# A change to a kernel

A Trainium2 kernel in raw Bass. Each change is traced through the code before it is run; then its result is given, and at the end why.

## The inputs

From the reference program:

~~~python
kernel_name = 'mk_flamingo_gated_d1_seqx_r4_fb8cf6'
~~~

The reference program's inputs, by name, type and shape:

~~~text
x: float32 [16, 256, 512]
ctx_2048: float32 [16, 256, 512]
g_xattn: float32 [1]
g_ffn: float32 [1]
L0_xattn_ssm_kernel: float32 [32, 512]
L0_xattn_D: float32 [32]
L0_ffn_conv_w: float32 [512, 2]
L0_ffn_Wq: float32 [512, 256]
L0_ffn_Wk: float32 [512, 256]
L0_ffn_Wv: float32 [512, 512]
L0_ffn_Wg: float32 [512, 512]
L0_ffn_router_w: float32 [16, 32, 2]
L0_ffn_Wout: float32 [512, 512]
~~~

## The kernel

This version passes the check below. Parts that the changes do not touch are left out, as marked.

~~~python
from contextlib import ExitStack
import numpy as np
import concourse.bass as bass
from concourse import mybir
ALU = mybir.AluOpType
ACT = mybir.ActivationFunctionType
F32 = mybir.dt.float32
F32R = mybir.dt.float32r
AX_X = mybir.AxisListType.X
AX_XY = mybir.AxisListType.XY
P = 128
EPS = 1e-5
C_ID, C_MASK, C_RANK, C_COS, C_SIN, C_COLS = 0, 128, 256, 384, 400, 416
C_ANTI, C_CENTRE, C_IND, C_END = 416, 544, 672, 676
def view(ap, dims):
    return bass.AP(tensor=ap.tensor, offset=ap.offset, ap=[ap.ap[0]] + dims)
def can_wait(value):
    return not isinstance(value, int) or value > 0
def flamingo_gated_layer(nc, x, ctx_t, g_xattn, g_ffn, ssm_kernel, ssm_D, conv_w, Wq, Wk, Wv_t, Wg,
                         router_w, Wout, consts, out):
    NB, ROWS, L = x.shape
    HD = NB // 2
    NH = ROWS // HD
    CH = L // P
    RH, HDV, RATIO = router_w.shape
    DK = Wq.shape[1]
    HDK = DK // RH
    DV = RH * HDV
# ... lines 29 to 31 left out
    HALF = HD // 2 * NB
# ... lines 33 to 36 left out
    G0 = V0 + DV
    PROJ = G0 + DV
# ... lines 39 to 41 left out
    with ExitStack() as stack:
# ... lines 43 to 50 left out
        const = sb("const", C_COLS)
        w_all_p = parts("w_all", CH, PROJ)
        w_out_p = parts("w_out", CH, L)
        w_conv = sb("w_conv", CH, 2)
        gates = sb("gates", 2)
        d_tap = sb("d_tap", 1)
        minus_half = sb("minus_half", RH)
# ... lines 58 to 72 left out
        toep = stack.enter_context(nc.sbuf_tensor("toep", [P, 2, 2, L], F32R))
        z_terms = sb("z_terms", CH, 8 * ROW)
        x2 = sb("x2", 4, L)
# ... lines 76 to 87 left out
        ratio = sb("ratio", RH)
        eps_w = sb("eps_w", RH)
        o_var = sb("o_var", RH)
        o_ve = sb("o_ve", RH)
        o_rstd = sb("o_rstd", RH)
        setup = ExitStack()
        taps = setup_sb("taps", P + L)
        taps_p = setup.enter_context(nc.sbuf_tensor("taps_p", [P, 2, P + L], F32R))
# ... lines 96 to 98 left out
        router_h = setup_sb("router_h", CH, P // HDV)
        wv_t = setup_sb("wv_t", CH, L)
        w_qk = setup_sb("w_qk", CH, 2 * DK)
        w_g = setup_sb("w_g", CH, DV)
        w_out = setup_sb("w_out", CH, L)
        setup.close()
        toep_raw = z_terms[:, CH - 1, 0:L]
        anti = z_terms[:, CH - 1, L:L + P]
        d_first = z_terms[:, CH - 1, L + P:L + P + 1]
        y_raw = sb("y_raw", CH, P)
        z_sum = y_raw
        yT_p = parts("yT", CH, P)
        qk_sb = sb("qk_sb", 2 * RH, HDK)
        rot_a = sb("rot_a", 2 * RH, HDK)
        rot_b = sb("rot_b", 2 * RH, HDK)
        v_sb = sb("v_sb", DV)
        gate_sb = sb("gate_sb", DV)
        qke = sb("qke", 2 * RH, HDK, RATIO)
        qeT = sb("qeT", CH, P)
        keT = sb("keT", CH, P)
        out_sb = sb("out_sb", 2, L)
        gated = sb("gated", DV)
        oT = sb("oT", CH, P)
        o_sq = sb("o_sq", RH, HDV)
        gatedT_p = parts("gatedT", CH, P)
        att = sb("att", CH, CH, P)
        bank = [stack.enter_context(nc.psum_tensor(f"bank{i}", [P, 512], F32)) for i in range(8)]
        ident = const[:, C_ID:C_ID + P]
        mask = const[:, C_MASK:C_MASK + P]
        rank = const[:, C_RANK:C_RANK + P]
# ... lines 129 to 133 left out
        s_stored = [sem(f"s_stored{i}") for i in range(2)]
# ... lines 135 to 144 left out
        gatedT_ps, zT_ps, out_ps, logit_ps, q_ps, v_ps, g_ps, cnt_ps = (
            sem(n) for n in ("gatedT_ps", "zT_ps", "out_ps", "logit_ps", "q_ps", "v_ps", "g_ps", "cnt_ps"))
        conv_ps = [sem(f"conv_ps{i}") for i in range(CH)]
        qeT_ps, keT_ps, qT_ps, xo_ps, oT_ps, o_ps = (
            sem(n) for n in ("qeT_ps", "keT_ps", "qT_ps", "xo_ps", "oT_ps", "o_ps"))
        attn_ps = [sem(f"attn_ps{i}") for i in range(CH)]
        gatedT_high, y_cur, y_ready, th_ready, qk_copied, v_copied, gate_ready = (
            sem(n) for n in ("gatedT_high", "y_cur", "y_ready", "th_ready", "qk_copied", "v_copied", "gate_ready"))
        qeT_sb, keT_sb, qx_ready, oT_sb, o_squared = (
            sem(n) for n in ("qeT_sb", "keT_sb", "qx_ready", "oT_sb", "o_squared"))
# ... lines 155 to 157 left out
        rot_prod, rot_ready, rstd1_ready, rstd2_ready, o_rstd_ready = (
            sem(n) for n in ("rot_prod", "rot_ready", "rstd1_ready", "rstd2_ready", "o_rstd_ready"))
        kv_ready = [sem(f"kv_ready{i}") for i in range(CH)]
        mul_done = [sem(f"mul_done{i}") for i in range(CH)]
        mask_done = [sem(f"mask_done{i}") for i in range(CH)]
        y_low, gatedT_ready = sem("y_low"), sem("gatedT_ready")
        sum_done = [sem(f"sum_done{i}") for i in range(CH)]
        (mul_last, y_conv, out_ready, ad_ready, u_ready, th1_ready, rth1_ready, ratio_ready, eps_ready,
         qke_ready, bn1_done, mv1_done, ve1_ready, nmr1_ready, qn_ready, x2_ready, bn2_done, mv2_done,
         ve2_ready, nmr2_ready, z_ready, o_summed, o_ve_ready, o_gated, gated_ready) = (
            sem(n) for n in ("mul_last", "y_conv", "out_ready", "ad_ready", "u_ready", "th1_ready", "rth1_ready",
                             "ratio_ready", "eps_ready", "qke_ready", "bn1_done", "mv1_done", "ve1_ready",
                             "nmr1_ready", "qn_ready", "x2_ready", "bn2_done", "mv2_done", "ve2_ready",
                             "nmr2_ready", "z_ready", "o_summed", "o_ve_ready", "o_gated", "gated_ready"))
        FIRST, LAST = -2, NH
        def run(eng, step):
            def peeled(h):
                step(h // 2, h % 2, h % 4, 0 <= h - 1, 0 <= h < NH, 0 <= h + 1 < NH, h + 2 < NH)
            for h in range(FIRST, LAST + 1):
                peeled(h)
        SCORE_BANKS = (2, 4, 5, 3)
        V_BANKS = (4, 5, 6, 3)
        PASSES = ((0, 0), (0, 1), (1, 0))
        block = stack.enter_context(nc.Block())
        @block.sync
        def _(eng):
# ... lines 184 to 186 left out
            eng.dma_start(toep_raw, bass.AP(tensor=first.tensor, offset=first.offset + 1, ap=[[1, P], [1, L]])
# ... lines 188 to 191 left out
            eng.dma_start(taps[0:NH, :], ssm_kernel).then_inc(s_taps_in, 16)
            eng.dma_start(d_tap[0:NH, :], ssm_D.rearrange("(h a) -> h a", a=1)).then_inc(s_taps_in, 16)
            eng.dma_start(kx[:, 1, :, :], ctx_t[1]).then_inc(s_kx[1], 16)
            eng.wait_ge(taps_ready, 2)
            eng.dma_start(taps_dram.ap(), taps_p[0:NH, :, :].bitcast(F32)).then_inc(s_taps_out, 16)
            eng.wait_ge(s_taps_out, 16)
            def toeplitz(p, h):
                src = taps_dram.ap()[h, 0, :]
                src = bass.AP(tensor=src.tensor, offset=src.offset + 1, ap=[[1, P], [P + L, 2], [1, L]])
                eng.dma_start(toep[:, p, :, :].bitcast(F32), src).then_inc(s_toep[p], 16)
            def step(t, p, q, tail, back, front, pre):
                h = 2 * t + p
                if pre:
# ... lines 205 to 207 left out
                    if can_wait(h + 1):
# ... lines 209 to 212 left out
                if not isinstance(h, int) or -1 <= h < NH - 3:
                    if can_wait(h + 2):
                        eng.wait_ge(kv_made[CH - 1], h + 2)
                    eng.dma_start(kx[:, 1 - p, :, :], ctx_t[h + 3]).then_inc(s_kx[1 - p], 16)
                if tail:
                    eng.wait_ge(out_ready, h)
                    eng.dma_start(og[h - 1], out_sb[:, 1 - p, :]).then_inc(s_stored[1 - p], 16)
            run(eng, step)
            for p in range(2):
                eng.wait_ge(s_stored[p], 16 * (NH // 2))
        @block.tensor
        def _(eng):
            def transpose4(dst, src, last):
                for c in range(CH):
                    ins = nc.tensor.transpose(dst[:, c * P:(c + 1) * P], src(c), ident)
                ins.then_inc(last, 1)
            def transpose_sums(h1):
                for c in range(CH):
                    eng.wait_ge(sum_done[c], h1 + 1)
                    ins = nc.tensor.transpose(bank[2][:, c * P:(c + 1) * P], z_sum[:, c, :], ident)
                ins.then_inc(xo_ps, 1)
            def conv(p, lc, h1):
                for mc in range(lc + 1):
                    if lc == mc:
                        eng.wait_ge(kv_ready[mc], h1 + 1)
                    for i, (a, b) in enumerate(PASSES):
                        ins = nc.tensor.matmul(bank[lc % 2][:, :], toep[:, 1 - p, a, (lc - mc) * P:(lc - mc + 1) * P],
                                               kv_p[b][:, 1 - p, mc, 0:FULL],
                                               start=(mc == 0 and i == 0), stop=(mc == lc and i == len(PASSES) - 1))
                        if mc == lc and i == len(PASSES) - 1:
                            ins.then_inc(conv_ps[lc], 1)
            def conv_last(p, h1):
                eng.wait_ge(kv_ready[CH - 1], h1 + 1)
                both = bank[2][:, :].rearrange("p (k n) -> p k n", k=2)
                for diag in range(CH):
                    taps_block = slice(diag * P, (diag + 1) * P)
# ... lines 249 to 251 left out
                    ins = nc.tensor.matmul(both[:, 0, diag * HALF:CH * HALF], toep[:, 1 - p, 1, taps_block],
                                           kv_pair[:, 0, 1 - p, 0:CH - diag, FULL:FULL + HALF],
                                           start=False, stop=(diag == CH - 1), skip_group_check=True)
                ins.then_inc(conv_last_ps, 1)
            def project(dst, src_p, w_p, c0, cols, done, low_ready, value, passes=range(len(PASSES))):
                for i in passes:
                    a, b = PASSES[i]
                    if a == 1:
                        eng.wait_ge(low_ready, value)
                    for c in range(CH):
                        ins = nc.tensor.matmul(dst[:, 0:cols], src_p[a][:, c, :], w_p[b][:, c, c0:c0 + cols],
                                               start=(i == 0 and c == 0), stop=(i == len(PASSES) - 1 and c == CH - 1))
                        if i == len(PASSES) - 1 and c == CH - 1:
                            ins.then_inc(done, 1)
            def prepare_logit_weights():
                eng.wait_ge(s_wv, 16)
                eng.wait_ge(router_step, 2)
                n = P // HDV
                for c in range(CH):
                    for d in range(CH):
                        ins = nc.tensor.matmul(bank[7][:, c * RH + d * n:c * RH + (d + 1) * n], wv_t[:, d, c * P:(c + 1) * P],
                                               router_h[:, d, :], start=True, stop=True)
                ins.then_inc(logit_w_ps, 1)
            def prepare_value_weights():
                for c in range(CH):
                    for d in range(CH):
                        ins = nc.tensor.matmul(bank[V_BANKS[c]][:, d * P:(d + 1) * P], wv_t[:, d, c * P:(c + 1) * P],
                                               prep[:, 0:P], start=True, stop=True)
                    ins.then_inc(v_w_ps, 1)
            eng.wait_ge(s_consts, 16)
            def step(t, p, q, tail, back, front, pre):
                h = 2 * t + p
                def attention_output():
# ... lines 285 to 287 left out
                    for c in range(CH):
                        for r in range(CH):
                            i = CH * c + r
                            ins = nc.tensor.matmul(bank[4][r * HDV:(r + 1) * HDV, c * P:(c + 1) * P],
                                                   v_sb[:, i * HDV:(i + 1) * HDV], att[:, r, c, :], start=True, stop=True)
                    ins.then_inc(oT_ps, 1)
# ... lines 294 to 300 stand in the diff
                    for c in range(CH):
                        for r in range(CH):
                            rows = slice(r * 32, r * 32 + 32)
                            ins = nc.tensor.matmul(bank[SCORE_BANKS[r]][:, c * P:(c + 1) * P], keT[rows, c, :],
# ... lines 305 to 310 stand in the diff
                        eng.wait_ge(keT_sb, h)
                    else:
                        eng.wait_ge(logit_low, 1)
                    transpose4(bank[7], lambda c: z[:, c * P:(c + 1) * P], zT_ps)
                if front:
# ... lines 316 to 321 left out
                    if can_wait(h + 1):
                        eng.wait_ge(mul_done[2], h + 1)
                    conv(p, 0, h + 1)
                    if can_wait(h + 1):
                        eng.wait_ge(mul_done[3], h + 1)
# ... lines 327 to 338 stand in the diff
                    elif can_wait(h + 1):
                        eng.wait_ge(x2_ready, h + 1)
                    conv_last(p, h + 1)
                if back:
# ... lines 343 to 346 left out
                    if can_wait(h):
                        eng.wait_ge(mask_done[3], h)
                    project(bank[3], yT_p, w_all_p, 0, DK, q_ps, y_low, h + 1, passes=(0, 1))
                    if can_wait(h - 1):
                        eng.wait_ge(out_ready, h - 1)
                    project(bank[6], yT_p, w_all_p, K0, DK + RH, logit_ps, y_low, h + 1, passes=(0, 1))
                    project(bank[3], yT_p, w_all_p, 0, DK, q_ps, y_low, h + 1, passes=(2,))
                    project(bank[6], yT_p, w_all_p, K0, DK + RH, logit_ps, y_low, h + 1, passes=(2,))
                if front:
                    eng.wait_ge(mul_done[1], h + 2)
                    conv(p, 3, h + 1)
                if back:
                    eng.wait_ge(u_ready, h + 1)
                    eng.wait_ge(qk_copied, h + 1)
                    nc.tensor.matmul(bank[6][:, 0:RH], rank, u[:, 0, :], start=True, stop=True).then_inc(cnt_ps, 1)
                if pre and h != -1:
                    eng.wait_ge(qn_ready, h + 3)
                    if front:
                        eng.wait_ge(mul_last, h + 2)
                    transpose4(bank[2], lambda c: qn[:, c * P:(c + 1) * P], qT_ps)
                if back:
# ... lines 368 to 383 stand in the diff
                        eng.wait_ge(g_low, 1)
                    project(bank[5], yT_p, w_all_p, G0, DV, g_ps, y_low, h + 1)
                if front:
                    if pre and h != -1:
                        eng.wait_ge(qx_ready, h + 3)
                    transpose_sums(h + 1)
                if h == -1:
# ... lines 391 to 412 stand in the diff
        def _(eng):
            eng.dma_start(const[:, :], consts[:, 0:C_COLS]).then_inc(s_consts, 16)
            eng.dma_start(prep[:, :], consts[:, C_CENTRE:C_END]).then_inc(s_prep, 16)
            eng.dma_start(router[:, :, :], router_w.rearrange("h v r -> (h v) r").rearrange("(c p) r -> p c r", p=P)
                          ).then_inc(s_prep, 16)
            def round_weights(c0, cols, src, loaded, n, done):
                eng.wait_ge(loaded, 16 * n)
                eng.activation(w_all_p[0][:, :, c0:c0 + cols], src[:, :, :], ACT.Copy).then_inc(done, 1)
            def round_logit_weights():
                eng.wait_ge(logit_w_ps, 1)
                eng.activation(w_all_p[0][:, :, LOG0:V0], bank[7][:, 0:CH * RH].rearrange("p (c n) -> p c n", c=CH), ACT.Copy
                               ).then_inc(logit_high, 1)
            def round_value_weights(c):
                eng.wait_ge(v_w_ps, c + 1)
                eng.activation(w_all_p[0][:, c, V0:G0], bank[V_BANKS[c]][:, :], ACT.Copy).then_inc(v_high, 1)
            def output_weights_high():
                eng.wait_ge(s_wout, 16)
                eng.activation(w_out_p[0][:, :, :], w_out[:, :, :], ACT.Copy).then_inc(wout_high, 1)
            def extend(dst, src, done):
                psum = src[:, :].rearrange("p (c n) -> p c n", c=CH)
                eng.activation(dst[:, :, 0:ROW], psum, ACT.Copy)
                eng.activation(dst[:, :, ROW:EXT], psum[:, :, 0:EXT - ROW], ACT.Copy).then_inc(done, 1)
            def kv_round(p, c, h2):
                eng.wait_ge(kv_made[c], h2 + 1)
                if can_wait(h2 - 1):
                    eng.wait_ge(conv_ps[CH - 1], h2 - 1)
                    eng.wait_ge(conv_last_ps, h2 - 1)
# ... lines 440 to 445 stand in the diff
                    if can_wait(h):
                        eng.wait_ge(y_low, h)
                    for c in range(CH):
                        ins = eng.activation(y_raw[:, c, :], bank[7][:, c * P:(c + 1) * P], ACT.Copy,
                                             scale=w_conv[:, c, 1:2])
                    ins.then_inc(y_cur, 1)
                if pre:
                    kv_round(p, 0, h + 2)
                if first_step:
                    eng.dma_start(wv_t[:, :, :], Wv_t.rearrange("(c p) n -> p c n", p=P)).then_inc(s_wv, 16)
                    eng.wait_ge(raw_d, 1)
                    eng.activation(toep[:, 0, 0, :], toep_raw, ACT.Copy).then_inc(toep_high, 1)
                if tail:
                    eng.wait_ge(oT_ps, h)
                    if can_wait(h - 1):
                        eng.wait_ge(o_ps, h - 1)
                    eng.activation(oT[:, :, :], bank[4][:, :].rearrange("p (c n) -> p c n", c=CH), ACT.Copy
# ... lines 463 to 465 left out
                if first_step:
                    eng.wait_ge(taps_d, 1)
                    eng.activation(taps_p[0:NH, 0, :], taps[0:NH, :], ACT.Copy).then_inc(taps_high, 1)
                    eng.dma_start(w_qk[:, :, 0:DK], Wq.rearrange("(c p) n -> p c n", p=P)).then_inc(s_wqk, 16)
                    eng.dma_start(w_qk[:, :, DK:2 * DK], Wk.rearrange("(c p) n -> p c n", p=P)).then_inc(s_wqk, 16)
                if back:
                    eng.wait_ge(y_conv, h + 1)
                    if can_wait(h):
                        eng.wait_ge(g_ps, h)
                    eng.activation(yT_p[0][:, :, :], y_raw[:, :, :], ACT.Silu).then_inc(y_high, 1)
                    eng.wait_ge(y_high, h + 1)
                    eng.activation(y_raw[:, :, :], y_raw[:, :, :], ACT.Silu).then_inc(y_ready, 1)
                if tail:
                    eng.wait_ge(o_ps, h)
                    if can_wait(h - 1):
                        eng.wait_ge(o_summed, h - 1)
                    eng.activation(o_sq[:, :, :], bank[4][:, :].rearrange("p (a n) -> p a n", n=HDV), ACT.Square
                                   ).then_inc(o_squared, 1)
                if front:
                    eng.wait_ge(conv_last_ps, h + 2)
                    if can_wait(h + 1):
                        eng.wait_ge(mul_last, h + 1)
                    eng.activation(y_last[:, :, :], bank[2][:, CH * HALF:2 * CH * HALF].rearrange("p (c n) -> p c n", c=CH),
                                   ACT.Copy).then_inc(last_copied, 1)
                if h == 0:
                    round_weights(G0, DV, w_g, s_wg, 1, g_high)
                if back:
                    eng.wait_ge(q_ps, h + 1)
                    if can_wait(h):
                        eng.wait_ge(rot_prod, 2 * h)
                    eng.activation(qk_sb[:, 0:RH, :], bank[3][:, 0:DK].rearrange("p (a n) -> p a n", n=HDK),
                                   ACT.Silu)
                    eng.wait_ge(logit_ps, h + 1)
                    eng.activation(qk_sb[:, RH:2 * RH, :], bank[6][:, 0:DK].rearrange("p (a n) -> p a n", n=HDK),
                                   ACT.Copy).then_inc(qk_copied, 1)
                    if can_wait(h):
                        eng.wait_ge(rth1_ready, h)
                    eng.activation(ad[:, :], bank[6][:, DK:DK + RH], ACT.Abs).then_inc(ad_ready, 1)
# ... lines 504 to 506 left out
                    eng.activation(th1[:, :], th[:, :], ACT.Copy, bias=1.0).then_inc(th1_ready, 1)
                if pre:
                    eng.wait_ge(rstd1_ready, h + 3)
                    eng.activation(nmr1[:, :], nmu1[:, :], ACT.Copy, scale=rstd1[:, 0:1]).then_inc(nmr1_ready, 1)
                    if can_wait(h + 2):
# ... lines 512 to 515 left out
                    if first_step:
                        eng.dma_start(gates[:, 0:1], g_xattn.rearrange("(a n) -> a n", a=1).partition_broadcast(P)
                                      ).then_inc(s_gates, 16)
                        eng.dma_start(gates[:, 1:2], g_ffn.rearrange("(a n) -> a n", a=1).partition_broadcast(P)
                                      ).then_inc(s_gates, 16)
                    if h == -1:
                        eng.wait_ge(s_gates, 48)
                        eng.activation(gates[:, :], gates[:, :], ACT.Tanh).then_inc(gates_ready, 1)
# ... lines 524 to 528 left out
                    if can_wait(h + 1):
                        eng.wait_ge(mul_last, h + 1)
                        eng.wait_ge(mul_done[CH - 1], h + 1)
# ... lines 532 to 535 left out
                        eng.dma_start(w_out[:, :, :], Wout.rearrange("(c p) n -> p c n", p=P)).then_inc(s_wout, 16)
                if back:
                    eng.wait_ge(v_ps, h + 1)
                    if can_wait(h):
                        eng.wait_ge(oT_ps, h)
# ... lines 541 to 557 stand in the diff
                    eng.wait_ge(qeT_ps, h + 1)
                    if can_wait(h):
                        for r in range(CH):
                            eng.wait_ge(attn_ps[r], h)
# ... lines 562 to 569 stand in the diff
                    eng.wait_ge(rstd2_ready, h + 2)
                    eng.activation(nmr2[:, :], nmu2[:, :], ACT.Copy, scale=rstd2[:, 0:1]).then_inc(nmr2_ready, 1)
                    if can_wait(h + 1):
                        eng.wait_ge(zT_ps, h + 1)
                    eng.wait_ge(nmr2_ready, h + 2)
                    eng.activation(z[:, :], x2[:, (q + 1) % 4, :], ACT.Identity, scale=rstd2[:, 0:1], bias=nmr2[:, 0:1]
# ... lines 576 to 581 left out
        def _(eng):
            eng.memset(minus_half[:, :], -0.5).then_inc(half_ready, 1)
            eng.wait_ge(half_ready, 1)
            def products(t, p, c, h2):
# ... lines 586 to 589 left out
                elif can_wait(h2):
                    eng.wait_ge(kv_ready[c + 2], h2)
                eng.tensor_tensor(view(kv[:, c % 2, 0:FULL], [[ROW, NROT], [1, ROW]]),
                                  view(kx[:, p, c, 0:ROW], [[0, NROT], [1, ROW]]),
                                  view(kx[:, p, c, 0:ROW], [[NB, NROT], [1, ROW]]), ALU.mult)
                eng.tensor_tensor(kv[:, c % 2, FULL:FULL + HALF], kx[:, p, c, 0:HALF],
                                  kx[:, p, c, HALF:2 * HALF], ALU.mult).then_inc(kv_made[c], 1)
            def kv_rest(p, c, h2):
                eng.wait_ge(kv_high[c], h2 + 1)
                eng.tensor_tensor(kv_p[1][:, p, c, :], kv[:, c % 2, :], kv_p[0][:, p, c, :].bitcast(F32), ALU.subtract
                                  ).then_inc(kv_ready[c], 1)
            def rsqrt(dst, src, n, ready, value, done):
                eng.wait_ge(ready, value)
                eng.tensor_tensor(dst[:, 0:n], src[:, 0:n], minus_half[:, 0:n], ALU.pow).then_inc(done, 1)
            def step(t, p, q, tail, back, front, pre):
# ... lines 605 to 607 left out
                if pre:
                    products(t, p, 0, h + 2)
                    products(t, p, 1, h + 2)
                if h == -2:
                    rsqrt(rstd1, ve1, 1, ve1_ready, h + 3, rstd1_ready)
# ... lines 613 to 623 stand in the diff
                    else:
                        eng.wait_ge(s_consts, 16)
                    eng.tensor_tensor(rot_a[:, :, :], qk_sb[:, :, :], view(const[:, C_COS:C_COS + 1], [[0, 2 * RH], [1, HDK]]),
                                      ALU.mult).then_inc(rot_prod, 1)
                    hf = HDK // 2
                    sin = const[:, C_SIN:C_SIN + 1]
                    eng.tensor_tensor(view(rot_b[:, 0, 0:1], [[HDK, 2 * RH], [hf, 2], [1, hf]]),
                                      view(qk_sb[:, 0, hf:hf + 1], [[HDK, 2 * RH], [-hf, 2], [1, hf]]),
                                      view(sin, [[0, 2 * RH], [hf, 2], [1, hf]]), ALU.mult).then_inc(rot_prod, 1)
                    eng.wait_ge(rot_prod, 2 * h + 2)
                    if can_wait(h):
                        eng.wait_ge(keT_ps, h)
                        eng.wait_ge(qeT_ps, h)
                    eng.tensor_tensor(qke[:, :, :, 0], rot_a[:, :, :], rot_b[:, :, :], ALU.add).then_inc(rot_ready, 1)
# ... lines 638 to 648 left out
        def _(eng):
            def split_taps_high():
                eng.wait_ge(s_taps_in, 32)
                eng.tensor_tensor(taps[0:NH, P:P + 1], taps[0:NH, P:P + 1], d_tap[0:NH, :], ALU.add).then_inc(taps_d, 1)
                eng.memset(u[:, :, :], 0.0).then_inc(taps_ready, 1)
            def split_taps_low():
                eng.wait_ge(taps_high, 1)
                eng.tensor_tensor(taps_p[0:NH, 1, :], taps[0:NH, :], taps_p[0:NH, 0, :].bitcast(F32), ALU.subtract
                                  ).then_inc(taps_ready, 1)
            def first_toeplitz():
                eng.wait_ge(s_raw, 48)
                eng.scalar_tensor_tensor(out=toep_raw[:, 0:P], in0=anti, scalar=d_first, in1=toep_raw[:, 0:P],
                                         op0=ALU.mult, op1=ALU.add).then_inc(raw_d, 1)
            def first_toeplitz_low():
                eng.wait_ge(raw_d, 1)
                eng.wait_ge(toep_high, 1)
                eng.tensor_tensor(toep[:, 0, 1, :], toep_raw, toep[:, 0, 0, :].bitcast(F32), ALU.subtract).then_inc(toep_first, 1)
            def first_rest(c):
                eng.wait_ge(kv_high[c], 1)
                eng.tensor_tensor(kv_p[1][:, 0, c, :], kv[:, c % 2, :], kv_p[0][:, 0, c, :].bitcast(F32), ALU.subtract
                                  ).then_inc(kv_ready[c], 1)
            def router_columns():
                eng.wait_ge(s_prep, 32)
                eng.tensor_tensor(router_d[:, :], router[:, :, 1], router[:, :, 0], ALU.subtract).then_inc(router_step, 1)
                eng.wait_ge(router_step, 1)
                n = P // HDV
                eng.tensor_tensor(router_h[:, :, :], view(prep[:, P:P + 1], [[0, CH], [1, n]]),
                                  view(router_d[:, 0:1], [[1, CH], [0, n]]), ALU.mult).then_inc(router_step, 1)
            def weights_low(c0, cols, src, high, done):
                eng.wait_ge(high, 1)
                eng.tensor_tensor(w_all_p[1][:, :, c0:c0 + cols], src[:, :, :],
                                  w_all_p[0][:, :, c0:c0 + cols].bitcast(F32), ALU.subtract).then_inc(done, 1)
            def logit_weights_low():
                eng.wait_ge(logit_high, 1)
                eng.tensor_tensor(w_all_p[1][:, :, LOG0:V0], bank[7][:, 0:CH * RH].rearrange("p (c n) -> p c n", c=CH),
                                  w_all_p[0][:, :, LOG0:V0].bitcast(F32), ALU.subtract).then_inc(logit_low, 1)
            def value_weights_low(c):
                eng.wait_ge(v_high, c + 1)
                eng.tensor_tensor(w_all_p[1][:, c, V0:G0], bank[V_BANKS[c]][:, :], w_all_p[0][:, c, V0:G0].bitcast(F32),
                                  ALU.subtract).then_inc(v_low, 1)
            def output_weights_low():
                eng.wait_ge(wout_high, 1)
                eng.tensor_tensor(w_out_p[1][:, :, :], w_out[:, :, :], w_out_p[0][:, :, :].bitcast(F32), ALU.subtract
                                  ).then_inc(wout_low, 1)
            def multiply(p, lc, h1):
                eng.wait_ge(conv_ps[lc], h1 + 1)
                if lc == 0:
                    eng.wait_ge(qx_ready, h1 + 1)
                    if can_wait(h1):
# ... lines 698 to 700 left out
                eng.tensor_tensor(view(z_terms[:, lc, 0:1], [[2 * ROW, NROT], [2, ROW]]),
                                  view(y[:, 0:1], [[ROW, NROT], [1, ROW]]),
                                  view(q, [[NB, NROT], [1, ROW]]), ALU.mult)
                first = 2 * NB + 1
                eng.tensor_tensor(view(z_terms[:, lc, first:first + 1], [[2 * (ROW + NB), NROT - 1], [2, ROW]]),
                                  view(y[:, ROW:ROW + 1], [[ROW, NROT - 1], [1, ROW]]),
                                  view(q, [[0, NROT - 1], [1, ROW]]), ALU.mult).then_inc(mul_done[lc], 1)
            def sum_terms(c, h1):
                eng.wait_ge(mul_last, h1 + 1)
                eng.wait_ge(mul_done[c], h1 + 1)
                if can_wait(h1):
                    eng.wait_ge(xo_ps, h1)
                eng.tensor_reduce(z_sum[:, c, :], view(z_terms[:, c, 0:1], [[2, ROW], [2 * ROW, NROT], [1, 2]]), AX_XY, ALU.add
                                  ).then_inc(sum_done[c], 1)
# ... lines 715 to 720 stand in the diff
                                         ).then_inc(qke_ready, 1)
            def multiply_last(p, h1):
                eng.wait_ge(conv_last_ps, h1 + 1)
                both = bank[2][:, :].rearrange("p (k c n) -> p k c n", k=2, c=CH)
                eng.wait_ge(last_copied, h1 + 1)
                eng.tensor_tensor(y_last[:, :, :], both[:, 0, :, :], y_last[:, :, :], ALU.add).then_inc(last_added, 1)
                eng.wait_ge(last_added, h1 + 1)
                y = view(y_last[:, 0, 0:1], [[HALF, CH], [NB, 4], [1, NB]])
                q = qx[:, 1 - p, 0, :]
                a, b = 1, 2 * (3 * ROW + HALF) + 1
                eng.tensor_tensor(view(z_terms[:, 0, a:a + 1], [[8 * ROW, CH], [2 * (ROW + NB), 4], [2, NB]]), y,
                                  view(q[:, HALF:HALF + 1], [[EXT, CH], [NB, 4], [1, NB]]), ALU.mult)
                eng.tensor_tensor(view(z_terms[:, 0, b:b + 1], [[8 * ROW, CH], [2 * NB, 4], [2, NB]]), y,
                                  view(q[:, 0:1], [[EXT, CH], [NB, 4], [1, NB]]), ALU.mult).then_inc(mul_last, 1)
            def norm_x(t, p, h):
# ... lines 736 to 741 left out
                if can_wait(h + 2):
                    eng.wait_ge(qn_ready, h + 2)
                eng.tensor_scalar(nmu1[:, :], mv1[:, 0:1], -1.0, None, ALU.mult)
                eng.tensor_scalar(ve1[:, :], mv1[:, 1:2], EPS, None, ALU.add).then_inc(ve1_ready, 1)
            def step(t, p, q, tail, back, front, pre):
                h = 2 * t + p
                setup_step = isinstance(h, int) and h == -1
# ... lines 749 to 755 left out
                if back:
                    eng.wait_ge(y_cur, h + 1)
                    for c in range(CH):
                        cur = y_raw[:, c, :].rearrange("p (j l) -> p j l", l=NB)[:, :, 1:NB]
                        prev = bank[7][:, c * P:(c + 1) * P].rearrange("p (j l) -> p j l", l=NB)[:, :, 0:NB - 1]
                        ins = eng.scalar_tensor_tensor(out=cur, in0=prev, scalar=w_conv[:, c, 0:1], in1=cur,
                                                       op0=ALU.mult, op1=ALU.add)
                    ins.then_inc(y_conv, 1)
# ... lines 764 to 767 left out
                if back:
                    eng.wait_ge(y_high, h + 1)
                    eng.wait_ge(y_ready, h + 1)
                    eng.tensor_tensor(yT_p[1][:, :, :], y_raw[:, :, :], yT_p[0][:, :, :].bitcast(F32), ALU.subtract
                                      ).then_inc(y_low, 1)
                if tail:
                    eng.wait_ge(o_squared, h)
                    eng.tensor_reduce(o_var[:, :], o_sq[:, :, :], AX_X, ALU.add).then_inc(o_summed, 1)
                    eng.wait_ge(o_summed, h)
                    eng.wait_ge(eps_ready, h)
                    eng.scalar_tensor_tensor(out=o_ve[:, :], in0=o_var[:, :], scalar=1.0 / HDV, in1=eps_w[:, :],
                                             op0=ALU.mult, op1=ALU.add).then_inc(o_ve_ready, 1)
                    eng.wait_ge(gate_ready, h)
# ... lines 781 to 786 stand in the diff
                    first_toeplitz()
                    split_taps_high()
                    first_toeplitz_low()
                    split_taps_low()
# ... lines 791 to 794 left out
                if back:
                    eng.wait_ge(ad_ready, h + 1)
                    if can_wait(h):
                        eng.wait_ge(cnt_ps, h)
                        eng.wait_ge(qke_ready, h)
# ... lines 800 to 811 stand in the diff
                if back:
                    eng.wait_ge(th1_ready, h + 1)
                    eng.reciprocal(rth1[:, :], th1[:, :]).then_inc(rth1_ready, 1)
                if front:
# ... lines 816 to 821 left out
                if back:
                    eng.wait_ge(rot_ready, h + 1)
                    if can_wait(h):
                        eng.wait_ge(keT_ps, h)
                        eng.wait_ge(qeT_ps, h)
                    eng.wait_ge(u_ready, h + 1)
                    signed_copy()
                if back:
# ... lines 830 to 839 stand in the diff
                    eng.wait_ge(xo_ps, h + 2)
                    if h == -1:
                        eng.wait_ge(gates_ready, 1)
                    eng.scalar_tensor_tensor(out=x2[:, (q + 1) % 4, :], in0=bank[2][:, :], scalar=gates[:, 0:1],
                                             in1=x_in[:, 1 - p, :], op0=ALU.mult, op1=ALU.add).then_inc(x2_ready, 1)
                    eng.wait_ge(x2_ready, h + 2)
                    eng.bn_stats(stats2[:, :], x2[:, (q + 1) % 4, :]).then_inc(bn2_done, 1)
# ... lines 847 to 850 left out
                    if can_wait(h + 1):
                        eng.wait_ge(z_ready, h + 1)
                    eng.tensor_scalar(nmu2[:, :], mv2[:, 0:1], -1.0, None, ALU.mult)
                    eng.tensor_scalar(ve2[:, :], mv2[:, 1:2], EPS, None, ALU.add).then_inc(ve2_ready, 1)
                if back:
                    eng.wait_ge(ratio_ready, h + 1)
                    eng.scalar_tensor_tensor(out=eps_w[:, :], in0=ratio[:, :], scalar=4 * EPS, in1=ratio[:, :],
                                             op0=ALU.mult, op1=ALU.mult).then_inc(eps_ready, 1)
                if setup_step:
                    weights_low(0, 2 * DK, w_qk, qk_high, qk_low)
                    for c in range(CH):
                        value_weights_low(c)
# ... lines 863 to 880 stand in the diff
    pos = p % NB
    same = (p[:, None] // NB == p[None, :] // NB) & (pos[:, None] <= pos[None, :])
    inv = (np.float32(1.0) / np.float32(10000.0) ** (np.arange(0, HDK, 2, dtype=np.float32) / np.float32(HDK)))
    f = pos[:, None].astype(np.float32) * inv[None, :].astype(np.float32)
    cos, sin = np.cos(f), np.sin(f)
    rank = same + np.diag(pos + 1.0)
    heads = p[:, None] // HDV == np.arange(P // HDV)[None, :]
    centre = np.eye(P) - heads @ heads.T / HDV
    parts = [np.eye(P), same * HDK ** -0.5 / 2, rank, cos, cos, -sin, sin, np.eye(P)[:, ::-1], centre, heads]
# ... lines 890 to 892 left out
def context_columns(ctx, HD, NH):
    NB, ROWS, L = ctx.shape
    a = ctx.reshape(NB, NH, HD, L // P, P)[..., ::-1].transpose(1, 4, 3, 2, 0)
    a = np.concatenate([a, a[:, :, :, :HD // 2]], axis=3)
    return np.ascontiguousarray(a.reshape(NH, P, L // P, (HD + HD // 2) * NB))
# ... lines 898 to 921 left out
~~~

## The check

Each version is built for the chip and then run in the instruction-level simulator with its race detector on. The run must end, and the outputs must be finite and agree with the reference within bounds. A version can fail by a data race, a semaphore race, a deadlock, NaN or inf, wrong values, a read of memory that it has not written, or a refusal by the build. The simulator fills memory that was never written with NaN and refuses most reads of bytes that still belong to an earlier tile. The race detector takes semaphore waits and drains, with what follows from them, as order. Queue order serves between TensorE's matmuls and transposes, except in the row-tile case below; on another engine it does not order a compute instruction's write after an earlier compute instruction's read, whatever the distance. It also counts as data races, when nothing orders them, two engines on one PSUM bank and 32-partition quadrant, reads included; two matmuls from different row tiles of one tiling mode into one bank and quadrant; and two Pool instructions in which different Q7 cores both read or both write the same 16 partitions, the cores being counted from each operand's start partition. A wait on an engine's compute instruction covers its earlier compute instructions. Most reads of SBUF or PSUM bytes last written under another tensor's name are refused, padding included.

## Change 1, to the kernel above

~~~diff
--- before.py
+++ after.py
@@ -294,7 +294,8 @@
                 def scores():
                     eng.wait_ge(qeT_sb, h + 1)
                     eng.wait_ge(keT_sb, h + 1)
-                    eng.wait_ge(gate_ready, h + 1)
+                    if h != LAST - 1:
+                        eng.wait_ge(gate_ready, h + 1)
                     if front:
                         eng.wait_ge(x2_ready, h + 2)
                     eng.wait_ge(v_copied, h + 1)
@@ -305,6 +306,43 @@
                                                    qeT[rows, c, :], start=True, stop=True)
                             if c == CH - 1:
                                 ins.then_inc(attn_ps[r], 1)
+                def output(h, passes):
+                    eng.wait_ge(gatedT_high, h)
+                    if h < NH:
+                        eng.wait_ge(ratio_ready, h + 1)
+                    project(bank[6], gatedT_p, w_out_p, 0, L, out_ps, gatedT_ready, h, passes=passes)
+                def turn_gated(h):
+                    eng.wait_ge(gated_ready, h)
+                    if h < NH:
+                        eng.wait_ge(y_conv, h + 1)
+                    transpose4(bank[7], lambda c: gated[:, c * P:(c + 1) * P], gatedT_ps)
+                def closing_attention():
+                    eng.wait_ge(qke_ready, h + 1)
+                    transpose4(bank[3], lambda c: qke[:, 4 * c:4 * c + 4, :, :], qeT_ps)
+                    eng.wait_ge(mul_done[CH - 1], h + 1)
+                    transpose4(bank[1], lambda c: qke[:, RH + 4 * c:RH + 4 * c + 4, :, :], keT_ps)
+                    project(bank[0], yT_p, w_all_p, G0, DV, g_ps, y_low, h + 1, passes=(0,))
+                    scores()
+                    project(bank[0], yT_p, w_all_p, G0, DV, g_ps, y_low, h + 1, passes=(1, 2))
+                def closing_output(h):
+                    for half in range(2):
+                        eng.wait_ge(gated_ready, h + half)
+                        if half == 0:
+                            eng.wait_ge(gatedT_ready, h - 1)
+                        for c in (2 * half, 2 * half + 1):
+                            ins = nc.tensor.transpose(bank[7][:, c * P:(c + 1) * P], gated[:, c * P:(c + 1) * P], ident)
+                        ins.then_inc(gatedT_ps, 1)
+                    for half in range(2):
+                        eng.wait_ge(gatedT_high, h + half)
+                        if half == 0:
+                            eng.wait_ge(out_ready, h - 1)
+                        for a, b in PASSES:
+                            if a == 1:
+                                eng.wait_ge(gatedT_ready, h + half)
+                            for c in (2 * half, 2 * half + 1):
+                                ins = nc.tensor.matmul(bank[6][:, 0:L], gatedT_p[a][:, c, :], w_out_p[b][:, c, 0:L],
+                                                       start=(c == 0 and a == 0 and b == 0), stop=(c == CH - 1 and a == 1))
+                    ins.then_inc(out_ps, 1)
                 if back:
                     eng.wait_ge(z_ready, h + 1)
                     if can_wait(h):
@@ -327,12 +365,17 @@
                     conv(p, 1, h + 1)
                 if tail:
                     attention_output()
+                if h == LAST:
+                    output(h - 1, (0,))
                 if front:
                     eng.wait_ge(mul_done[0], h + 2)
                     conv(p, 2, h + 1)
                 if tail:
                     eng.wait_ge(oT_sb, h)
                     transpose4(bank[4], lambda c: oT[:, c, :], o_ps)
+                if h == LAST:
+                    output(h - 1, (1, 2))
+                    closing_output(h)
                 if front:
                     if can_wait(h):
                         eng.wait_ge(mask_done[0], h)
@@ -368,16 +411,14 @@
                     if can_wait(h):
                         eng.wait_ge(o_gated, h)
                     project(bank[4], yT_p, w_all_p, V0, DV, v_ps, y_low, h + 1)
-                if tail:
-                    eng.wait_ge(gated_ready, h)
-                    if back:
-                        eng.wait_ge(y_conv, h + 1)
-                    else:
-                        eng.wait_ge(keT_sb, h)
-                    transpose4(bank[7], lambda c: gated[:, c * P:(c + 1) * P], gatedT_ps)
+                if tail and back and h != LAST - 1:
+                    turn_gated(h)
                 if h == -1:
                     prepare_logit_weights()
-                if back:
+                if h == LAST - 1:
+                    closing_attention()
+                    turn_gated(h)
+                elif back:
                     if can_wait(h):
                         eng.wait_ge(mask_done[2], h)
                     if h == 0:
@@ -391,22 +432,17 @@
                     eng.wait_ge(qn_ready, h + 3)
                     transpose4(bank[0], lambda c: qn[:, c * P:(c + 1) * P], qT_ps)
                     prepare_value_weights()
-                if back:
+                if back and h != LAST - 1:
                     eng.wait_ge(qke_ready, h + 1)
                     transpose4(bank[3], lambda c: qke[:, 4 * c:4 * c + 4, :, :], qeT_ps)
                     if tail:
                         eng.wait_ge(gatedT_ready, h)
                     transpose4(bank[7], lambda c: qke[:, RH + 4 * c:RH + 4 * c + 4, :, :], keT_ps)
-                if tail:
+                if tail and back and h != LAST - 1:
                     if h == 1:
                         eng.wait_ge(wout_low, 1)
-                    eng.wait_ge(gatedT_high, h)
-                    if back:
-                        eng.wait_ge(ratio_ready, h + 1)
-                    else:
-                        eng.wait_ge(out_ready, h - 1)
-                    project(bank[6], gatedT_p, w_out_p, 0, L, out_ps, gatedT_ready, h)
-                if back:
+                    output(h, range(len(PASSES)))
+                if back and h != LAST - 1:
                     scores()
             run(eng, step)
         @block.scalar
@@ -440,6 +476,17 @@
                 eng.activation(kv_p[0][:, p, c, :], kv[:, c % 2, :], ACT.Copy).then_inc(kv_high[c], 1)
             def step(t, p, q, tail, back, front, pre):
                 h = 2 * t + p
+                def gated_high(h, c0, c1):
+                    eng.wait_ge(gatedT_ps, h + c0 // 2)
+                    if c0 == 0 and can_wait(h - 1):
+                        eng.wait_ge(out_ps, h - 1)
+                    eng.activation(gatedT_p[0][:, c0:c1, :], bank[7][:, c0 * P:c1 * P].rearrange("p (c n) -> p c n", n=P),
+                                   ACT.Copy).then_inc(gatedT_high, 1)
+                def open_gate(b):
+                    eng.wait_ge(g_ps, h + 1)
+                    if can_wait(h):
+                        eng.wait_ge(gated_ready, h)
+                    eng.activation(gate_sb[:, :], bank[b][:, :], ACT.Silu).then_inc(gate_ready, 1)
                 first_step = isinstance(h, int) and h == -2
                 if back:
                     eng.wait_ge(zT_ps, h + 1)
@@ -541,17 +588,10 @@
                     eng.activation(v_sb[:, :], bank[4][:, :], ACT.Copy).then_inc(v_copied, 1)
                 if h == 0:
                     output_weights_high()
-                if tail:
-                    eng.wait_ge(gatedT_ps, h)
-                    if can_wait(h - 1):
-                        eng.wait_ge(out_ps, h - 1)
-                    eng.activation(gatedT_p[0][:, :, :], bank[7][:, :].rearrange("p (c n) -> p c n", c=CH), ACT.Copy
-                                   ).then_inc(gatedT_high, 1)
-                if back:
-                    eng.wait_ge(g_ps, h + 1)
-                    if can_wait(h):
-                        eng.wait_ge(gated_ready, h)
-                    eng.activation(gate_sb[:, :], bank[5][:, :], ACT.Silu).then_inc(gate_ready, 1)
+                if tail and back and h != LAST - 1:
+                    gated_high(h, 0, CH)
+                if back and h != LAST - 1:
+                    open_gate(5)
                 if pre and h != -1:
                     kv_round(p, 2, h + 2)
                 if back:
@@ -562,8 +602,15 @@
                     eng.activation(qeT[:, :, :], bank[3][:, :].rearrange("p (c n) -> p c n", c=CH), ACT.Copy
                                    ).then_inc(qeT_sb, 1)
                     eng.wait_ge(keT_ps, h + 1)
-                    eng.activation(keT[:, :, :], bank[7][:, :].rearrange("p (c n) -> p c n", c=CH), ACT.Copy
+                    keT_bank = bank[1] if h == LAST - 1 else bank[7]
+                    eng.activation(keT[:, :, :], keT_bank[:, :].rearrange("p (c n) -> p c n", c=CH), ACT.Copy
                                    ).then_inc(keT_sb, 1)
+                if h == LAST - 1:
+                    open_gate(0)
+                    gated_high(h, 0, CH)
+                if h == LAST:
+                    gated_high(h, 0, 2)
+                    gated_high(h, 2, CH)
                 if pre and h != -1:
                     kv_round(p, 3, h + 2)
                 if front:
@@ -613,11 +660,18 @@
                 if pre:
                     kv_rest(p, 0, h + 2)
                     kv_rest(p, 1, h + 2)
-                if tail:
+                if h == LAST - 1:
+                    eng.wait_ge(rot_ready, h + 1)
+                if h == LAST:
+                    eng.wait_ge(o_ve_ready, h)
+                    for half in range(2):
+                        cols = slice(half * RH // 2, (half + 1) * RH // 2)
+                        eng.tensor_tensor(o_rstd[:, cols], o_ve[:, cols], minus_half[:, cols], ALU.pow).then_inc(o_rstd_ready, 1)
+                elif tail:
                     rsqrt(o_rstd, o_ve, RH, o_ve_ready, h, o_rstd_ready)
                 if pre and h >= 0:
                     rsqrt(rstd1, ve1, 1, ve1_ready, h + 3, rstd1_ready)
-                if back:
+                if back and h != LAST - 1:
                     eng.wait_ge(qk_copied, h + 1)
                     if can_wait(h):
                         eng.wait_ge(rot_ready, h)
@@ -715,6 +769,37 @@
             def mask_scores(r):
                 eng.tensor_tensor(att[:, r, :, :], bank[SCORE_BANKS[r]][:, :].rearrange("p (c n) -> p c n", c=CH),
                                   view(mask[:, 0:1], [[0, CH], [1, P]]), ALU.mult).then_inc(mask_done[r], 1)
+            def closing_rotation(h):
+                eng.wait_ge(qk_copied, h + 1)
+                eng.wait_ge(rot_ready, h)
+                eng.tensor_tensor(rot_a[:, :, :], qk_sb[:, :, :], view(const[:, C_COS:C_COS + 1], [[0, 2 * RH], [1, HDK]]),
+                                  ALU.mult).then_inc(rot_prod, 1)
+                hf = HDK // 2
+                eng.tensor_tensor(view(rot_b[:, 0, 0:1], [[HDK, 2 * RH], [hf, 2], [1, hf]]),
+                                  view(qk_sb[:, 0, hf:hf + 1], [[HDK, 2 * RH], [-hf, 2], [1, hf]]),
+                                  view(const[:, C_SIN:C_SIN + 1], [[0, 2 * RH], [hf, 2], [1, hf]]), ALU.mult
+                                  ).then_inc(rot_prod, 1)
+                eng.wait_ge(rot_prod, 2 * h + 2)
+                eng.wait_ge(keT_ps, h)
+                eng.wait_ge(qeT_ps, h)
+                eng.tensor_tensor(qke[:, :, :, 0], rot_a[:, :, :], rot_b[:, :, :], ALU.add).then_inc(rot_ready, 1)
+            def apply_rstd(h, a0, a1):
+                eng.wait_ge(o_rstd_ready, h + 2 * a0 // RH)
+                eng.wait_ge(o_gated, h)
+                heads = gated[:, a0 * HDV:a1 * HDV].rearrange("p (a n) -> p a n", n=HDV)
+                eng.tensor_tensor(heads, heads, view(o_rstd[:, a0:a0 + 1], [[1, a1 - a0], [0, HDV]]), ALU.mult
+                                  ).then_inc(gated_ready, 1)
+            def gated_low(h, c0, c1):
+                eng.wait_ge(gatedT_high, h + c0 // 2)
+                eng.tensor_tensor(gatedT_p[1][:, c0:c1, :], bank[7][:, c0 * P:c1 * P].rearrange("p (c n) -> p c n", n=P),
+                                  gatedT_p[0][:, c0:c1, :].bitcast(F32), ALU.subtract).then_inc(gatedT_ready, 1)
+            def add_output(h):
+                t, p, q = h // 2, h % 2, h % 4
+                eng.wait_ge(out_ps, h)
+                if h >= 3:
+                    eng.wait_ge(s_stored[1 - p], 16 * (t + p - 1))
+                eng.scalar_tensor_tensor(out=out_sb[:, 1 - p, :], in0=bank[6][:, :], scalar=gates[:, 1:2],
+                                         in1=x2[:, (q - 1) % 4, :], op0=ALU.mult, op1=ALU.add).then_inc(out_ready, 1)
             def signed_copy():
                 eng.scalar_tensor_tensor(out=qke[:, :, :, 1], in0=qke[:, :, :, 0], scalar=2.0,
                                          in1=view(u[:, 0, 0:1], [[1, 2 * RH], [0, HDK]]), op0=ALU.mult, op1=ALU.mult
@@ -781,6 +866,8 @@
                     if can_wait(h - 1):
                         eng.wait_ge(gatedT_ps, h - 1)
                     eng.tensor_tensor(gated[:, :], bank[4][:, :], gate_sb[:, :], ALU.mult).then_inc(o_gated, 1)
+                if h == LAST - 1:
+                    closing_rotation(h)
                 if pre and h != -1:
                     norm_x(t, p, h)
                 if h == -2:
@@ -800,12 +887,8 @@
                     eng.tensor_scalar(u[:, :, :], view(bank[6][:, DK:DK + 1], [[0, 2], [1, RH]]), 0.0, 0.5, ALU.is_gt, ALU.subtract).then_inc(u_ready, 1)
                 if h == 0:
                     weights_low(G0, DV, w_g, g_high, g_low)
-                if tail:
-                    eng.wait_ge(o_rstd_ready, h)
-                    eng.wait_ge(o_gated, h)
-                    eng.tensor_tensor(gated[:, :].rearrange("p (a n) -> p a n", n=HDV),
-                                      gated[:, :].rearrange("p (a n) -> p a n", n=HDV),
-                                      view(o_rstd[:, 0:1], [[1, RH], [0, HDV]]), ALU.mult).then_inc(gated_ready, 1)
+                if tail and back and h != LAST - 1:
+                    apply_rstd(h, 0, RH)
                 if front:
                     sum_terms(0, h + 1)
                     sum_terms(1, h + 1)
@@ -830,10 +913,10 @@
                     eng.wait_ge(cnt_ps, h + 1)
                     eng.wait_ge(rth1_ready, h + 1)
                     eng.tensor_tensor(ratio[:, :], rth1[:, :], bank[6][:, 0:RH], ALU.mult).then_inc(ratio_ready, 1)
-                if tail:
-                    eng.wait_ge(gatedT_high, h)
-                    eng.tensor_tensor(gatedT_p[1][:, :, :], bank[7][:, :].rearrange("p (c n) -> p c n", c=CH),
-                                      gatedT_p[0][:, :, :].bitcast(F32), ALU.subtract).then_inc(gatedT_ready, 1)
+                if h == LAST - 1:
+                    apply_rstd(h, 0, RH)
+                elif tail and back:
+                    gated_low(h, 0, CH)
                 if setup_step:
                     logit_weights_low()
                 if front:
@@ -863,18 +946,23 @@
                 if h == 0:
                     output_weights_low()
                     eng.wait_ge(wout_low, 1)
-                if tail:
-                    eng.wait_ge(out_ps, h)
-                    if not isinstance(h, int) or h >= 3:
-                        eng.wait_ge(s_stored[1 - p], 16 * (t + p - 1))
-                    eng.scalar_tensor_tensor(out=out_sb[:, 1 - p, :], in0=bank[6][:, :], scalar=gates[:, 1:2],
-                                             in1=x2[:, (q - 1) % 4, :], op0=ALU.mult, op1=ALU.add).then_inc(out_ready, 1)
+                if tail and back and h != LAST - 1:
+                    add_output(h)
                 if back:
                     for r in range(CH):
                         eng.wait_ge(attn_ps[r], h + 1)
                         if r == 0 and can_wait(h):
                             eng.wait_ge(oT_ps, h)
                         mask_scores(r)
+                if h == LAST - 1:
+                    gated_low(h, 0, CH)
+                if h == LAST:
+                    add_output(h - 1)
+                    for half in range(2):
+                        apply_rstd(h, half * RH // 2, (half + 1) * RH // 2)
+                    for half in range(2):
+                        gated_low(h, 2 * half, 2 * half + 2)
+                    add_output(h)
             run(eng, step)
 def shape_constants(NB, HDK, HDV):
     p = np.arange(P)
~~~

### Trace

1. The hunks, in order.
 - Tensor `scores`: the `gate_ready` wait is dropped at h = LAST-1.
 - New tensor helpers: `output`, `turn_gated`, `closing_attention` (banks 3, 1, 0, then the score banks 2, 4, 5, 3) and `closing_output` (banks 7 and 6, in halves).
 - Tensor step: at LAST, `output(h-1)` is placed in two parts around the oT transposes, then `closing_output(h)`. At LAST-1, `closing_attention` and `turn_gated` replace the g projection into bank 5, the keT transposes into bank 7 and the output projection.
 - Scalar: `gated_high(h, c0, c1)`, `open_gate(b)`, keT read from bank 1 at LAST-1, two half calls at LAST.
 - Pool: at LAST, `o_rstd` in two halves with two increments; at LAST-1 the rotation is gone and a `rot_ready` wait is added.
 - Vector: `closing_rotation`, `apply_rstd`, `gated_low`, `add_output`, and their new placing at LAST-1 and LAST.

2. Shapes and flags. CH is 4 with L = 512. The rows r*HDV of `attention_output` give HDV = 32, so RH = 16. LAST = NH. Step NH-1 has tail and back; step NH has tail only.

3. Does dropping `gate_ready` in `scores` expose bank 5? At LAST-1 the gate projection goes to bank 0, so bank 5 last held the scores of step h-1, read by `mask_scores(2)`. The q projection is preceded by `eng.wait_ge(mask_done[3], h)`, and a wait on a Vector instruction covers its earlier ones, so banks 2, 4, 5 and 3 are free of old mask reads. Bank 4's v result is closed by `v_copied, h + 1`, and bank 3's qeT by `qeT_sb, h + 1`.

4. Banks 1 and 0 in `closing_attention`. Their last users are conv 3 and conv 2 for h1 = h. `eng.wait_ge(mul_done[CH - 1], h + 1)` stands before both uses, and `multiply` 3 comes after `multiply` 2 in Vector's count. The gate group in bank 0 is split into pass 0 and passes 1, 2, with the scores between in other banks. `start` stays on i = 0, c = 0 only, so the written-bits of bank 0 survive.

5. Does step LAST-1 deadlock? Vector's `closing_rotation` waits on `qk_copied` h+1 from Scalar, which needs `q_ps` and `logit_ps`; those precede `closing_attention`. Pool waits for `rot_ready` h+1 and then computes `o_rstd`. Vector reaches `apply_rstd` afterwards and raises `gated_ready` to h. Scalar copies qeT and keT, which lets the scores run, then `open_gate(0)` waits for `g_ps` h+1 and `gated_ready` h. `turn_gated` follows on the tensor queue, then `gated_high`, then Vector's `gated_low` after the masks. No cycle appears in the printed lines.

6. Semaphores at LAST-1. `rot_ready` and `rot_prod` now take increments from Vector where Pool gave them before. Vector first waits `rot_ready, h`, which Pool's last rotation raises after its `rot_prod` increments, so the two producers are ordered. `turn_gated` into bank 7 waits on `y_conv, h + 1`, which follows the Scalar reads through `y_cur`. That place holds.

7. Counts at LAST = N. `output(N-1)` waits for `gatedT_high` N-1 and `ratio_ready` N, and raises `out_ps` to N-1 once, since i = 2 occurs in one call only. `add_output(N-1)` raises `out_ready` to N-1, for which the bank 6 matmuls of `closing_output` wait. `o_rstd_ready` goes to N and N+1, and `apply_rstd` waits for h + 2*8//16 = N+1 in its second half. `gatedT_ps`, `gatedT_high` and `gatedT_ready` reach N and N+1 the same way. All counts can be met.

8. Bank 7 in `closing_output`. Half 0 waits `gated_ready, N` and `gatedT_ready, N-1`, transposes chunks 0 and 1 into columns 0 to 255, and raises `gatedT_ps` to N. Scalar's `gated_high(h, 0, 2)` wakes on `gatedT_ps` N and reads columns 0 to 255 of bank 7. Half 1 on the tensor queue waits only `eng.wait_ge(gated_ready, h + half)` with half = 1, then writes columns 256 to 511 of the same bank on all 128 partitions.

 What orders that Scalar read against the half 1 write? `gated_ready` N+1 comes from the second `apply_rstd`, whose waits are `o_rstd_ready` N+1 (Pool, after `o_ve_ready`) and `o_gated` N. None of these depends on `gated_high(h, 0, 2)`. The `gatedT_high` wait stands in the later loop, after both halves' transposes. So the TensorE write and the ScalarE read of bank 7 are unordered in both directions. Disjoint columns do not help: the Trainium skill's PSUM page says a collision is per bank and quadrant, and that disjoint columns still raise it.

9. A second pair in the same place. Vector's `gated_low(h, 0, 2)` waits `gatedT_high` N and reads bank 7 columns 0 to 255. Scalar's `gated_high(h, 2, CH)` waits only `gatedT_ps` N+1 and reads columns 256 to 511. Two different engines read the same bank and quadrants with nothing between them; the PSUM page counts reads against reads as well.

10. Remaining places. The two `apply_rstd` halves write disjoint columns of `gated` in SBUF, so the half 0 transposes do not meet the half 1 write. `gatedT_p[0]` is guarded by `out_ps, h - 1` before the first half. In bank 6, `start` is set once, on c = 0 of pass (0, 0), and half 1 accumulates onto it. The values look right.

11. Weighing. No deadlock, semaphore fault or wrong number was found. The split of the last turn through bank 7 leaves TensorE, ScalarE and VectorE touching one bank without order, which the race detector counts whatever the columns. The forecast is a data race at the last step, first between the half 1 transposes and `gated_high(h, 0, 2)`.

Verdict before the run: it fails with a data race (chance of passing: 4 in 100).

### Result

The version failed with a data race.

~~~text
PsumBankConflict: PSUM bank conflict (core 0): PE WRITE(bank7) and the earlier Activation READ(bank7) both use PSUM bank 7, partitions 0-31, and nothing orders them: the earlier instruction is Activation instruction #950 and engine PE is only synchronized with Activation instructions through #949.
Prior Instruction I-9554 : ACT Activation wait:S[out_ps]>=31 out=[dt.float32r@gatedT_high_set:[[512, 128], [1, 256]]] in=[dt.float32@bank7_set:[[512, 128], [1, 256]], 0, 1, 0] func=ActivationFunctionType.Copy  update:S[gatedT_high]++1
Current Instruction I-7009 :  PE Matmult wait:S[gated_ready]>=33 out=[dt.float32@bank7_set+256:[[512, 128], [1, 128]]] in=[dt.float32@const_set:[[416, 128], [1, 128]], dt.float32@gated_set+256:[[512, 128], [1, 128]]] start_tensor_calc=True stop_tensor_calc=True is_transpose=True tile_size=(128, 128) tile_position=(0, 0) 
~~~

## Trying a fix

Steps 8 and 9 found it. Activation #950 is `gated_high(h, 0, 2)`, the PE write at `bank7_set+256` is half 1, and its `gated_ready` 33 leaves Activation covered only through #949. Bank 5, idle after `mask_scores(2)`, should carry half 1, keeping the halves overlapped.

~~~diff
--- before.py
+++ after.py
@@ -331,5 +331,6 @@
                             eng.wait_ge(gatedT_ready, h - 1)
                         for c in (2 * half, 2 * half + 1):
-                            ins = nc.tensor.transpose(bank[7][:, c * P:(c + 1) * P], gated[:, c * P:(c + 1) * P], ident)
+                            ins = nc.tensor.transpose(bank[5 if half else 7][:, c * P:(c + 1) * P],
+                                                      gated[:, c * P:(c + 1) * P], ident)
                         ins.then_inc(gatedT_ps, 1)
                     for half in range(2):
@@ -481,5 +482,6 @@
                     if c0 == 0 and can_wait(h - 1):
                         eng.wait_ge(out_ps, h - 1)
-                    eng.activation(gatedT_p[0][:, c0:c1, :], bank[7][:, c0 * P:c1 * P].rearrange("p (c n) -> p c n", n=P),
+                    src = bank[5 if c0 else 7]
+                    eng.activation(gatedT_p[0][:, c0:c1, :], src[:, c0 * P:c1 * P].rearrange("p (c n) -> p c n", n=P),
                                    ACT.Copy).then_inc(gatedT_high, 1)
                 def open_gate(b):
@@ -792,5 +794,6 @@
             def gated_low(h, c0, c1):
                 eng.wait_ge(gatedT_high, h + c0 // 2)
-                eng.tensor_tensor(gatedT_p[1][:, c0:c1, :], bank[7][:, c0 * P:c1 * P].rearrange("p (c n) -> p c n", n=P),
+                src = bank[5 if c0 else 7]
+                eng.tensor_tensor(gatedT_p[1][:, c0:c1, :], src[:, c0 * P:c1 * P].rearrange("p (c n) -> p c n", n=P),
                                   gatedT_p[0][:, c0:c1, :].bitcast(F32), ALU.subtract).then_inc(gatedT_ready, 1)
             def add_output(h):
~~~

Each bank now carries one chain: transposes, `gatedT_ps`, Scalar copy, `gatedT_high`, Vector subtract. Bank 5's last reader is `mask_scores(2)` of step LAST-1, which precedes the `gated_ready` increment that half 1 waits for. Calls with c0 = 0 keep bank 7, and no semaphore count changes, so no new deadlock arises. The remaining risk is a second fault in the closing steps that the first one hid, including one resting on left-out lines. Chance of passing: 88 in 100.

The patched version passed the check.

The pass confirms that nothing unordered is left between the halves and that every wait in steps LAST-1 and LAST is met; it was not run on a chip. The patch cures the fault and adds no wait, so the overlap of the halves stays and nothing of the change is given up. The three hunks belong together and were tested only as one.

## Why change 1 failed

The deciding rule is that a collision goes by bank and quadrant, not by address; it comes from the check's own text and from the Trainium skill's PSUM page. Before the change, one `gatedT_ps` increment followed all four transposes, then came one ScalarE copy and one VectorE subtract, so bank 7 passed whole from engine to engine.

A run on the chip could go wrong: the PSUM page measures error 1004 and wrong read data when such accesses overlap.

The trace in hindsight. The forecast was right, and step 8 decided it. Step 9's second pair, Vector's `gated_low(h, 0, 2)` against ScalarE's `gated_high(h, 2, CH)`, was not reported by the failing run; the code has it, and the patched version does not, since those reads fall in banks 7 and 5. The failing run reports one conflict, inside step LAST, so it does not settle whether the last counts of step 7 are met; the patched version, with the same waits, completes. Step 4 leans on the left-out lines of `multiply` for which bank is read.

To carry over. When a PSUM handoff is split into column halves to overlap engines, check that each half has its own bank or that the next half's write waits for the previous half's readers; disjoint columns of one bank are no protection.
